# A change to a kernel

A Trainium2 kernel in raw Bass. Each change is traced through the code before it is run; then its result is given, and at the end why.

## The inputs

From the reference program:

~~~python
kernel_name = 'mk_pixart_seq_d2_seqx_r4_b3f794'
~~~

The reference program's inputs, by name, type and shape:

~~~text
x: float32 [2, 1024, 256]
cond_1024: float32 [2, 256]
ctx_1024: float32 [2, 154, 256]
L0_xcond_ln_gamma: float32 [256]
L0_xcond_ln_beta: float32 [256]
L0_xcond_Wq: float32 [256, 256]
L0_xcond_Wk: float32 [256, 256]
L0_xcond_Wv: float32 [256, 256]
L0_xcond_router_W: float32 [768, 3]
L0_xcond_router_b: float32 [3]
L0_xcond_e_w1: float32 [3, 768, 512]
L0_xcond_e_b1: float32 [3, 512]
L0_xcond_e_w2: float32 [3, 512, 256]
L0_xcond_e_b2: float32 [3, 256]
L0_xcond_gate_w1: float32 [768, 256]
L0_xcond_gate_b1: float32 [256]
L0_xcond_gate_w2: float32 [256, 256]
L0_xcond_gate_b2: float32 [256]
L0_xcond_out_w: float32 [256, 256]
L0_xcond_out_b: float32 [256]
L1_xcond_Wq: float32 [256, 256]
L1_xcond_bq: float32 [256]
L1_xcond_Wkv: float32 [256, 512]
L1_xcond_bkv: float32 [512]
L1_xcond_Wp: float32 [256, 256]
L1_xcond_bp: float32 [256]
L1_xcond_Wss_q: float32 [256, 512]
L1_xcond_bss_q: float32 [512]
L1_xcond_Wss_kv: float32 [256, 512]
L1_xcond_bss_kv: float32 [512]
~~~

## The kernel

This version passes the check below. Parts that the changes do not touch are left out, as marked.

~~~python
from contextlib import ExitStack
import concourse.bass as bass
from concourse import mybir
F32 = mybir.dt.float32
F32R = mybir.dt.float32r
ALU = mybir.AluOpType
ACT = mybir.ActivationFunctionType
AX = mybir.AxisListType
P = 128
BATCH, SEQ, D, CTX = 2, 1024, 256, 154
KC = D // P
TILE = 256
# ... lines 13 to 16 left out
EXPERTS, RH = 3, 512
ZCOLS = D + EXPERTS * RH
UCOLS = 256
NU = ZCOLS // UCOLS
HEADS, DH = 16, D // 16
PAIRS = HEADS // 2
GROUPS = HEADS // 4
PACKS = GROUPS // 2
STACK = 96
# ... lines 26 to 36 left out
LAST = NT - 1
NEXT = LAST - 1
# ... lines 39 to 41 left out
C_ID, C_HEAD, C_ROW, C_PAIR, C_GROUP, C_SIGN, C_LOW, C_SEL = 0, 128, 130, 134, 136, 141, 142, 143
C_VEC = 151
BCOLS = 16
# ... lines 45 to 51 left out
def shape_constants(np):
    c = np.zeros((P, NCONST), np.float32)
    row = np.arange(P)
# ... lines 55 to 69 left out
def packed(np, v):
# ... lines 71 to 78 left out
    hidden = np.concatenate([v["L0_xcond_gate_w1"]] + [v["L0_xcond_e_w1"][e] for e in range(EXPERTS)], axis=1)
# ... lines 80 to 93 left out
    proj = v["L1_xcond_Wp"].reshape(HEADS, DH, D)[heads].reshape(PACKS, 2, 4, DH, D).transpose(2, 1, 3, 0, 4)
# ... lines 95 to 98 left out
    bias = np.concatenate([v["L0_xcond_gate_b1"], v["L0_xcond_e_b1"].reshape(-1)])
# ... lines 100 to 106 left out
STEPS = {
# ... lines 108 to 164 left out
    "vector": {
# ... lines 166 to 191 left out
        "row": ["l"],
        "dup": ["d"],
        "sums": ["r"],
        "out": ["o"],
        "outl": ["l"],
        "proj": ["o"],
        "last": ["o"],
    },
    "gpsimd": {
# ... lines 201 to 208 left out
        "low": ["n"],
        "h": ["l"],
        "qn": ["rstd"],
        "sel": ["s"],
        "zero": ["h", "l0", "l1"],
        "bias": ["x"],
        "sum": ["s"],
    },
}
DELAY = {
    "tensor": {
        "norm": 1.4, "qx": 0.31, "prob": 1.4, "keyx": 0.3, "qx_last": 0.2,
    },
    "scalar": {
        "cv": -4.9, "ck": 0.3, "fold": 0.1, "vw": 0.54, "vt": 0.3, "w2": 0.6, "keyx": 0.6, "norm": 1.9, "att": 0.7,
        "logit": 1.7, "z": 0.81, "h": 0.3, "gate": 0.4, "qx": 0.4, "query": 0.1, "row": -0.4, "score": 0.2,
# ... lines 225 to 227 left out
    "vector": {
        "fold": -0.6, "vw": 0.6, "vt": 0.6, "w2": 0.6, "att": 0.2, "route": 0.4, "logit": 1.6, "z": 1, "evac": 0.5,
        "query": 0, "most": 0.43, "row": 0.4, "proj": 2.5, "last": -0.2, "key": 0.6, "mod": 0.1, "bq": -0.3, "cb": 0,
# ... lines 231 to 233 left out
    "gpsimd": {
        "h": 0.6, "ln": 0.86, "qn": -0.2, "low": 0.9, "keyn": 1.2, "split": 2.1,
    },
    "sync": {
        "query": 13.4, "row": -3.6, "proj": 1.5, "last": -2.1, "key": -0.9, "place": 11.3, "query_last": 3.7,
# ... lines 239 to 241 left out
LOOP = 2 * NU
AGAIN = TPB - 1
FIRST = 5
PLAN = {
    "dup": (37.2, 49.2), "za": -0.4, "step": 1.99, "z": 0.38, "h": 1.5, "p": 3.3, "again": -6.4, "vw": -38.8,
    "ln": -5.7, "norm": 1.6, "low": 6.6, "att": 7.9, "prob": 9.1, "route": 12.3, "logit": 14.4, "res": 17.4,
    "qn": 18.4, "shift": 18.5, "xhat": 19.3, "qx": 19.54, "qlow": 20.1, "query": 20.7,
    "most": (22.11, 22.29, 23.89, 24.92, 26.01, 26.34, 27.35, 28.05), "row": (29.2, 30.6),
    "stack": (15.3, 16.8, 20.9, 23.1),
    "score": (32, 32.1, 32.1, 32.7, 33.5, 33.7, 34.2, 34.3, 34.3, 35.4, 35.5, 35.6),
    "value": (33.88, 34.18, 35.92, 35.93), "raw": (35.5, 36.9), "sum": 36.4, "sums": (38.1, 47.7),
    "out": (38.34, 56.69), "outl": (43.37, 97.85), "bias": 26.2, "proj": 43.6, "last": (16, 59.3), "reload": 45.3, "init": 5.2,
}
PLAN_OF = {
    0: {
        "most": (21.92, 23.13, 24.17, 24.59, 25.33, 27.11, 27.44, 28.14), "qlow": 19.3, "query": 19.9, "qn": 17.5,
        "h": 1.3, "qx": 18.7, "xhat": 18.2,
    },
    1: {
        "logit": 15.4, "z": 0.62, "ln": 0.2,
    },
    2: {
# ... lines 264 to 268 left out
    5: {
        "value": (33.8, 34.8, 35.8, 35.81),
    },
    6: {
        "init": 6.5, "score": (30.5, 30.6, 30.6, 31.3, 31.4, 31.6, 31.9, 31.9, 31.9, 32.5, 32.6, 33),
        "raw": (34.4, 34.5), "proj": 47.7, "most": (21.9, 22, 24.8, 25.8, 26.5, 27.3, 27.4, 28),
        "value": (31.83, 31.84, 34.15, 34.75), "norm": 1.79, "stack": (16.3, 16.7, 21.5, 21.9),
    },
    7: {
        "route": 13.2, "most": (19.2, 19.2, 19.3, 19.4, 19.4, 19.6, 20.3, 20.5), "init": 5.6, "sums": (28.4, 36), "bias": 21,
        "za": -0.73, "score": (22.06, 22.59, 22.73, 23.07, 23.16, 23.16, 23.63, 23.73, 24.03, 24.23, 24.34, 24.54),
        "outl": (33.4, 33.8), "row": (19.96, 21.53), "h": 1.2, "p": 3.5, "last": (39.5, 39.7), "query": 18.06,
        "xhat": 17.7, "value": (23.2, 23.5, 24.7, 25.8), "proj": 38, "logit": 14.9, "out": (27.3, 33.2),
        "raw": (23.1, 28.7), "qlow": 18, "qx": 17.62, "dup": (24.9, 28.7), "step": 1.96,
    },
}
SETUP = {
    "vw": (1.6, 3, 3.8, 4.5, 6.1, 7.7, 8.2), "vt": (0.8, 2, 2.9, 3.9, 7.1, 9.1, 10.7),
    "unit": (0.99, 2.23, 3.75, 4.08, 9.23, 9.4, 9.94), "w2": (7.4, 10.3, 11.1, 13, 14.2, 17.9), "norm": -0.3,
    "low": 1.7, "att": 2, "prob": 2.8, "route": 3.8, "logit": 4.75, "cb": 4.3, "bq": 12.2, "split": (8.74, 13.12),
    "keyn": (11.4, 12.5), "keyx": (12.4, 13.8), "key": (13.4, 17.8), "mod": (9.2, 9.6, 10.3, 10.6), "ck": 10.8,
    "fold": (0.6, 12), "late": (6.6, 14.9), "ln": -6.8, "silu": -0, "group": 1.1, "gsplit": 5.6, "setup2": -12,
    "bias1": -7.9,
    "fill": (120.23, 120.27, 120.77, 120.82, 121.09, 121.76, 121.98, 127.05, 127.63, 128.86, 129.54, 129.71, 131.45, 131.47),
    "sel": 114.7, "unstack": 105, "bias2": (26.4, 26.7), "zero": 102.7,
# ... lines 294 to 296 left out
def schedule():
    table = []
    def place(slot, *keys):
        for key in keys:
            table.append((slot, key))
    def plan(t, name):
        return PLAN_OF.get(t, {}).get(name, PLAN[name])
    for name in ("setup", "load", "warm"):
        place(-9, (name, 0))
    place(0, ("cv", 0), ("ck", 0), ("cv", 1))
    for name in ("ln", "silu", "group", "gsplit", "setup2", "bias1", "cb", "bq"):
        place(SETUP[name], (name, 0))
    for u in range(NU):
        place(SETUP["unit"][u], ("unit", u))
        place(SETUP["vw"][u], ("vw", 0, u))
        place(SETUP["vt"][u], ("vt", u))
    for name in ("norm", "low", "att", "prob", "route", "logit"):
        place(SETUP[name], (name, 0))
    for u in range(1, NU):
        place(SETUP["w2"][u - 1], ("w2", u))
    place(SETUP["ck"], ("ck", 1))
    for i in range(MODS):
        place(SETUP["mod"][i], ("mod", i))
    for i in range(2):
        for name in ("late", "split", "keyn", "keyx", "key", "fold"):
            place(SETUP[name][i], (name, i))
    for name in ("zero", "sel", "unstack"):
        place(SETUP[name], (name, 0))
    for i in range(2):
        place(SETUP["bias2"][i], ("bias2", i))
    for i in range(FILLS):
        place(SETUP["fill"][i], ("fill", i))
    for t in range(NT):
        at = FIRST + LOOP * t
        for u in range(NU):
            begin = at + u * plan(t, "step")
            for name in ("za", "z", "h", "p"):
                place(begin + plan(t, name), (name, t, u))
            if u == 0:
                place(begin + plan(t, "p"), ("gate", t))
            elif u % 2 == 0:
                place(begin + plan(t, "p"), ("evac", t, u // 2))
            if t == AGAIN:
                place(begin + plan(t, "again"), ("again", u))
                place(begin + plan(t, "vw"), ("vw", 1, u))
        if t:
            for name in ("ln", "norm", "low", "att", "prob", "route", "logit"):
                place(at - LOOP + plan(t, name), (name, t))
        for name in ("res", "qn", "shift", "xhat", "qx", "qlow", "query"):
            place(at + plan(t, name), (name, t))
        if t >= PLAIN:
            place(at + plan(t, "init"), ("init", t))
        for r in range(GROUPS):
            place(at + plan(t, "stack")[r], ("stack", t, r))
        for c in range(PAIRS):
            place(at + plan(t, "most")[c], ("most", t, 2 * c), ("most", t, 2 * c + 1))
        for w in range(SCORES):
            place(at + plan(t, "score")[w], ("score", t, w))
        for g in range(GROUPS):
            place(at + plan(t, "value")[g], ("value", t, g))
        for h in range(2):
            place(at + plan(t, "raw")[h], ("raw", t, h))
        if t < LAST:
# ... lines 360 to 366 stand in the diff
            for i in range(2):
                place(at + plan(t, "last")[i], ("last", i))
        elif t + SLOTS < NT:
            place(at + plan(t, "reload"), ("reload", t))
    return table
def order(engine):
    delays = DELAY[engine]
    def delay(key):
        return delays.get(f"{key[0]}_last" if key[1] == LAST else key[0], delays.get(key[0], 0.0))
    placed = [(slot + delay(key), key) for slot, key in schedule()]
# ... lines 377 to 383 stand in the diff
    "init": lambda t: t - PLAIN,
    "evac": lambda t, j: EXPERTS * t + j - 1, "most": lambda t, u: NSUB * PAIRS * t + u,
    "score": lambda t, w: SCORES * t + w, "value": lambda t, g: GROUPS * t + g,
    "raw": lambda t, h: 2 * t + h,
}
def ring_users():
    users = [key for key in order("tensor") if key[0] in ("most", "row", "score") or key[0:2] == ("vw", 1)]
    return {key: (n % MRING, users[n - MRING] if n >= MRING else None) for n, key in enumerate(users)}
def build(nc, a, out):
    with ExitStack() as ctx:
        def sem(name):
            return ctx.enter_context(nc.semaphore(name))
# ... lines 396 to 400 left out
        S = psum("score_banks", [P, MRING, 512])
        V0 = psum("value_bank", [P, 512])
        def halves(bank):
            return bank.rearrange("p (k n) -> p k n", k=2)
        at = [(nc.sbuf_base + 63) // 64 * 64]
        def put(name, shape, dt=F32, offset=None):
# ... lines 407 to 409 left out
            o = at[0] if offset is None else offset
            if offset is None:
                at[0] += (size + 31) // 32 * 32
# ... lines 413 to 422 left out
        CN = put("constants", [P, NCONST])
# ... lines 424 to 430 left out
        weights_at = at[0]
# ... lines 432 to 436 left out
        experts_at = at[0]
# ... lines 438 to 458 left out
        BQ = put("query_bias", [P, KC, BATCH])
# ... lines 460 to 474 left out
        PR = put("router_probs", [P, 2, NSUB, EXPERTS])
# ... lines 476 to 514 left out
        GWR, CBF, CBH, _ = run(hidden_at, [("gate_out_raw", [P, KC, D], F32), ("second_bias_full", [P, D], F32),
                                           ("second_bias_high", [P, D], F32R)])
        BR, BRH, BRL, _ = run(high_at, [("hidden_bias", [ZCOLS // BCOLS, BCOLS], F32), ("hidden_bias_high", [ZCOLS // BCOLS, BCOLS], F32R),
# ... lines 518 to 527 left out
        SD, AH, AL, PK, _ = out_buffers(exps_at, "")
        SDL, AHL, ALL, PKL, _ = out_buffers(weights_at, "last_")
# ... lines 530 to 532 left out
        QSL, RAWL, spare = run(experts_at, [
# ... lines 534 to 538 left out
        NMS, SELT, SELB, after = run(weights_at + 2 * 4 * KC * ZCOLS + 4 * ZCOLS, [
            ("max_halves", [MROWS, 2, TILE], F32R), ("head_rows_of_tails", [MROWS, PAIRS // 2, P], F32R), ("head_rows", [MROWS, PAIRS], F32R)])
# ... lines 541 to 544 left out
        XH2, KX, K1, after = run(R1, [("x_hat2", [P, 2, D], F32), ("ctx_mod_T", [P, KC, 224], F32),
                                      ("keys1", [P, KC, KCOLS], F32)])
        keep = R1 + 3 * 4 * KC * TILE
        assert after <= keep
        KMH, KML, VTM, after = run(keep, [("keys1_high", [P, KC, 2, CTX], F32R), ("keys1_low", [P, KC, 2, CTX], F32R),
                                          ("tail_values", [P, D], F32)])
        assert after <= exps_at
        WPR = put("proj_w_raw", [P, PACKS, D], offset=exps_at)
        at[0] = max(end1, end2)
        setup_at = at[0]
        CXL = put("context_tokens", [P, BATCH, 2, D])
        QL = put("queries_low", [P, KC, TILE], F32R, offset=at[0])
        WQR = put("query_w_raw", [P, KC, D])
        XH1 = put("x_hat1", [P, NSUB, D], offset=R1 + 2 * 4 * KC * TILE)
        BP, NMH, NML, _ = run(setup_at, [("proj_bias", [P, D], F32), ("max_high", [HEADS, TILE], F32R),
                                         ("max_low", [HEADS, TILE], F32R)])
        bias_at = at[0]
        BV = put("value_bias_row", [P, D])
        PP = put("pair_rows", [KROWS, 2, CTX], F32R)
        BX = put("expert_bias", [P, 2, D], offset=bias_at)
        BX3 = put("expert_bias3", [P, D], offset=columns_at)
        steps_of = {}
        def step_sem(engine, stage):
            made = sem(f"{engine}_{stage}")
# ... lines 569 to 580 left out
        (vector_setup, vector_bias1, vector_fold, vector_vw, vector_vt, vector_w2, vector_cb, vector_silu,
         vector_group, vector_mod, vector_bq, vector_keyn, vector_key, vector_ln, vector_att, vector_prob,
         vector_route, vector_logit, vector_z, vector_init, vector_evac, vector_res, vector_qn, vector_qlow,
         vector_query, vector_most, vector_row, vector_dup, vector_sums, vector_out, vector_outl, vector_proj,
# ... lines 585 to 589 left out
        vector_results = sem("vector_results")
        small_loaded = sem("small_loaded")
        fold_loaded = [sem(f"fold{u}_loaded") for u in range(1, NU)]
        gate_w_loaded = sem("gate_w_loaded")
        first_loaded = [sem(f"first{i}_loaded") for i in range(3)]
        bias_placed = sem("bias_placed")
        x_loaded = [sem(f"x_slot{i}_loaded") for i in range(SLOTS)]
        unit_loaded = [sem(f"unit_ring{i}_loaded") for i in range(URING)]
        hidden_bias_loaded = sem("hidden_bias_loaded")
        out_w_loaded = sem("out_w_loaded")
        broadcasts_loaded = sem("broadcasts_loaded")
        modulation_w_loaded = sem("modulation_w_loaded")
        kv_w_loaded = sem("kv_w_loaded")
        context_tokens_loaded = sem("context_tokens_loaded")
        value_b_loaded = sem("value_b_loaded")
        query_w_loaded = sem("query_w_loaded")
        proj_w_loaded = sem("proj_w_loaded")
        again_loaded = [sem(f"again_ring{i}_loaded") for i in range(2)]
        keys_placed = [sem(f"keys{b}_placed") for b in range(BATCH)]
        pair_placed = [sem(f"query_pairs{r}_placed") for r in range(GROUPS)]
# ... lines 610 to 615 stand in the diff
                return INSTANCE[key[0]](*key[1:])
            return key[1]
        def upto(semaphore, key, step):
            names = steps_of[id(semaphore)]
            return instance(key) * len(names) + names.index(step) + 1
        ring_of = ring_users()
        class Count:
            n = 0
            def one(self):
                self.n += 1
                return 1
# ... lines 627 to 641 left out
        def raw(ap):
            return ap.bitcast(F32)
# ... lines 644 to 651 left out
        def out_tiles(t):
            if t < NEXT:
                return SD, AH, AL, PK
            return (SDN, AHN, ALN, PKN) if t == NEXT else (SDL, AHL, ALL, PKL)
        own_rows, other_rows = CN[:, C_HEAD:C_HEAD + 1], CN[:, C_HEAD + 1:C_HEAD + 2]
        def parity(ap, heads, o, dims):
            return ap.rearrange(heads, q=PACKS, o=2, **dims)[:, :, o]
        def raw_of(t):
            return RAWL if t == LAST else RAW
# ... lines 661 to 664 left out
        def proj_bank(t, s):
            if t == LAST:
                return Z[:, s, 0:D]
            return (H if t == NEXT else V0)[:, D * s:D * s + D]
# ... lines 669 to 672 left out
        def tail_bank(u):
            return (S[:, 2, :], O, V0)[u] if u < 3 else S[:, 2, :]
# ... lines 675 to 678 left out
        def _(sp):
# ... lines 680 to 687 left out
            def load(key):
# ... lines 689 to 696 left out
                for i, part in enumerate((BRH, BRL)):
                    for b in range(BATCH):
                        row = STACK + 2 + i
                        sp.dma_start(raw(VWD[row:row + 1, b, :]), raw(part[:, :])).then_inc(bias_placed, 16)
# ... lines 701 to 758 left out
            def row(key):
# ... lines 760 to 763 left out
                high, low, rows = row_source(t, h)
# ... lines 765 to 778 left out
            def proj(key):
# ... lines 780 to 793 left out
                    sp.wait_ge(tensor_key, upto(tensor_key, ("key", 1), "vt"))
                sp.dma_start(WS[:, u % 2, :, :], a["units"][u, :, KC:2 * KC, :]).then_inc(again_loaded[u % 2], 16)
            def reload(key):
# ... lines 797 to 804 left out
        def _(act):
# ... lines 806 to 850 left out
            def w2(key):
                u = key[1]
                act.wait_ge(tensor_w2, upto(tensor_w2, key, "m"))
                nc.scalar.mul(W2h[:, 2 * (u - 1):2 * u, :], halves(V0[:, :]), 0.25).then_inc(scalar_w2, 1)
            def split(key):
                high, full, loaded = ((WQh, WQR, query_w_loaded), (WPh, WPR, proj_w_loaded))[key[1]]
                act.wait_ge(loaded, 16)
                nc.scalar.copy(high[:, :, :], full[:, :, :]).then_inc(scalar_split, 1)
            def expert_bias(key):
                i = key[1]
                act.wait_ge(tensor_bias2, upto(tensor_bias2, key, "m"))
                if i:
                    nc.scalar.copy(BX3[:, :], V0[:, 0:D]).then_inc(scalar_bias2, 1)
# ... lines 864 to 866 left out
                nc.scalar.copy(BX[:, :, :], halves(V0[:, :])).then_inc(scalar_bias2, 1)
            def keyx(key):
# ... lines 869 to 873 left out
                for m in range(KC):
                    nc.scalar.activation(KX[:, m, 0:CTX], S[:, 0, 160 * m:160 * m + CTX], ACT.Identity,
                                         scale=MOD[:, 4 + m, b:b + 1], bias=MOD[:, 6 + m, b:b + 1])
                    nc.scalar.activation(KX[:, m, CTX:CTX + TAIL], S[:, 0, 160 * m + P:160 * m + CTX], ACT.Identity,
                                         scale=MOD[:, 4 + m, b:b + 1], bias=MOD[:, 6 + m, b:b + 1]).then_inc(scalar_keyx, 1)
            def norm(key):
                t = key[1]
                act.wait_ge(tensor_norm, upto(tensor_norm, key, "t"))
                if t:
                    act.wait_ge(gpsimd_low, upto(gpsimd_low, ("low", t - 1), "n"))
                for m in range(KC):
                    nc.scalar.activation(NXf[:, m, :], H[:, TILE * m:TILE * m + TILE], ACT.Identity, scale=GAM[:, m:m + 1],
                                         bias=BET[:, m:m + 1]).then_inc(scalar_norm, 1)
            def low(key):
# ... lines 888 to 912 left out
            def hidden(key):
# ... lines 914 to 923 left out
            def high(key):
# ... lines 925 to 936 left out
            def x_hat(key):
                t = key[1]
                act.wait_ge(vector_qn, upto(vector_qn, ("qn", t), "shift"))
# ... lines 940 to 945 left out
                for s in range(NSUB):
                    last = nc.scalar.activation(XH1[:, s, :], X[:, t % SLOTS, s, :], ACT.Identity, scale=RS1[:, s:s + 1],
                                                bias=SF1[:, s:s + 1])
                last.then_inc(scalar_xhat, 1)
            def qx(key):
# ... lines 951 to 953 left out
                for m in range(KC):
                    nc.scalar.mul(XQh[:, m, :], H[:, TILE * m:TILE * m + TILE], MOD[:, m, b:b + 1]).then_inc(scalar_qx, 1)
            def query(key):
# ... lines 957 to 964 left out
                for f in range(KC):
                    nc.scalar.activation(QH[:, f, :], H[:, TILE * f:TILE * f + TILE], ACT.Identity,
                                         bias=BQ[:, f, b:b + 1]).then_inc(scalar_query, 1)
            def row(key):
                t, h = key[1:]
                act.wait_ge(tensor_row, upto(tensor_row, key, "m"))
                high, _, rows = row_source(t, h)
                if t == LAST:
                    act.wait_ge(gpsimd_sel, upto(gpsimd_sel, ("sel", 0), "s"))
                elif t:
                    act.wait_ge(maxima_placed, 16 * 4 * t)
                nc.scalar.mul(high, S[0:rows, ring_of[key][0], 0:TILE], -1.0).then_inc(scalar_row, 1)
            def score(key):
                t, w = key[1:]
                if w >= ERING:
                    act.wait_ge(tensor_value, upto(tensor_value, ("value", t, (w - ERING) // 3), "v"))
                elif t == LAST:
                    act.wait_ge(tensor_value, upto(tensor_value, ("value", NEXT, GROUPS - 1), "v"))
                elif t:
                    act.wait_ge(tensor_proj, upto(tensor_proj, ("proj", t - 1), "o"))
                act.wait_ge(tensor_score, upto(tensor_score, key, "s"))
                nc.scalar.activation(E[:, w % ERING, :], S[:, ring_of[key][0], :], ACT.Exp).then_inc(scalar_score, 1)
            def raws(key):
                t, h = key[1:]
                act.wait_ge(tensor_value, upto(tensor_value, ("value", t, 2 * h + 1), "v"))
                if t == LAST:
                    act.wait_ge(tensor_p, upto(tensor_p, ("p", LAST, NU - 1), "p"))
# ... lines 992 to 997 stand in the diff
                g = packs_of(t, h)
                act.wait_ge(vector_out, upto(vector_out, key, "o"))
                nc.scalar.copy(out_tiles(t)[1][:, g, :], out_tiles(t)[3][:, g, :]).then_inc(scalar_out, 1)
            parts = {"setup": setup, "silu": silu, "cv": context_v, "ck": context_k, "fold": fold, "gsplit": gate_split, "unit": unit, "vw": context_w, "vt": context_tail,
                     "w2": w2, "split": split, "bias2": expert_bias, "keyx": keyx, "norm": norm, "low": low, "att": att, "route": route, "logit": logit,
                     "z": hidden, "h": high, "gate": gate, "xhat": x_hat, "qx": qx, "query": query, "row": row,
                     "score": score, "raw": raws, "out": outs}
# ... lines 1005 to 1008 left out
        def _(dve):
            v = nc.vector
            results = Count()
            def statistics(own_sem, key, chunks, stats, mean_var, source):
                for s, rows in chunks:
                    v.bn_stats(stats[0:rows, s, :], source(s)[0:rows, :]).then_inc(vector_results, results.one())
                dve.wait_ge(vector_results, results.n)
                for s, rows in chunks:
                    v.bn_aggr(mean_var[0:rows, s, :], stats[0:rows, s, :]).then_inc(vector_results, results.one())
                dve.wait_ge(vector_results, results.n)
                v.tensor_scalar(mean_var[:, :, 1], mean_var[:, :, 1], EPS, None, ALU.add).then_inc(own_sem, 1)
            tokens = [(s, P) for s in range(NSUB)]
            def split_low(dst, full, high):
                return v.tensor_tensor(dst, full, raw(high), ALU.subtract)
# ... lines 1023 to 1028 left out
            def hidden_bias(key):
                dve.wait_ge(hidden_bias_loaded, 16)
                v.tensor_copy(BRH[:, :], BR[:, :]).then_inc(vector_results, results.one())
                dve.wait_ge(vector_results, results.n)
                split_low(BRL[:, :], BR[:, :], BRH[:, :]).then_inc(vector_bias1, 1)
            def silu(key):
                dve.wait_ge(scalar_silu, upto(scalar_silu, key, "tc"))
                v.scalar_tensor_tensor(out=COT[:, :, :], in0=TC[:, :, :], scalar=1.0, in1=CO[:, :, :],
                                       op0=ALU.add, op1=ALU.mult).then_inc(vector_silu, 1)
            def groups(key):
# ... lines 1039 to 1044 left out
                v.tensor_scalar(scales, scales, 1.0, None, ALU.add)
# ... lines 1046 to 1049 left out
            def mod(key):
# ... lines 1051 to 1054 left out
                v.scalar_tensor_tensor(out=MOD[:, m, :], in0=S[:, i % 2, 0:2 * BATCH].rearrange("p (m b) -> p m b", m=2),
                                       scalar=0.5, in1=BSS[:, m].unsqueeze(2).to_broadcast([P, 2, BATCH]),
                                       op0=ALU.mult, op1=ALU.add).then_inc(vector_mod, 1)
            def query_bias(key):
# ... lines 1059 to 1062 left out
                v.tensor_tensor(BQ[:, :, :], S[:, 1, 0:KC * BATCH].rearrange("p (f b) -> p f b", f=KC),
                                BQ0[:, :].unsqueeze(2).to_broadcast([P, KC, BATCH]), ALU.add).then_inc(vector_bq, 1)
            def fold(key):
# ... lines 1066 to 1072 left out
                v.tensor_copy(VRF[0:STACK, 1, 0:EXPERTS], S[0:STACK, 0, 4:4 + EXPERTS]).then_inc(vector_results, results.one())
                dve.wait_ge(vector_results, results.n)
                v.tensor_copy(VRC[:, b, :, 0:4], VRF[:, :, :]).then_inc(vector_results, results.one())
                dve.wait_ge(vector_results, results.n)
                split_low(VRC[:, b, 0, 4:8], VRF[:, 0, :], VRC[:, b, 0, 0:4])
                split_low(VRC[64:STACK, b, 1, 0:4], VRF[64:STACK, 1, :], VRC[64:STACK, b, 1, 0:4]).then_inc(vector_fold, 1)
                v.tensor_tensor(RC[:, b, :], S[:, 0, 8:8 + EXPERTS], RB[:, :], ALU.add).then_inc(vector_fold, 1)
# ... lines 1080 to 1093 left out
            def w2(key):
                u = key[1]
                dve.wait_ge(scalar_w2, upto(scalar_w2, key, "h"))
                v.scalar_tensor_tensor(out=W2l[:, 2 * (u - 1):2 * u, :], in0=halves(V0[:, :]), scalar=0.25,
                                       in1=raw(W2h[:, 2 * (u - 1):2 * u, :]), op0=ALU.mult, op1=ALU.subtract).then_inc(vector_w2, 1)
            def bias_out(key):
# ... lines 1100 to 1103 left out
                last.then_inc(vector_results, results.one())
                dve.wait_ge(vector_results, results.n)
                v.tensor_copy(CBH[:, :], CBF[:, :]).then_inc(vector_results, results.one())
                dve.wait_ge(vector_results, results.n)
                v.scalar_tensor_tensor(out=CB[:, :], in0=raw(CBH[:, :]), scalar=CN[:, C_HEAD:C_HEAD + 1], in1=CBF[:, :],
                                       op0=ALU.mult, op1=ALU.subtract).then_inc(vector_cb, 1)
# ... lines 1110 to 1117 left out
            def pair_keys(key):
# ... lines 1119 to 1154 left out
                v.tensor_tensor(VTM[:, :], S[:, 2, D:2 * D], BV[:, :], ALU.add).then_inc(vector_results, results.one())
                dve.wait_ge(vector_results, results.n)
# ... lines 1157 to 1168 left out
            def att(key):
# ... lines 1170 to 1176 left out
                v.tensor_tensor(LG[:, :, :], bank[:, :, CTX:CTX + EXPERTS],
                                RC[:, b, :].unsqueeze(1).to_broadcast([P, NSUB, EXPERTS]), ALU.add).then_inc(vector_att, 1)
# ... lines 1179 to 1187 left out
            def logit(key):
# ... lines 1189 to 1192 left out
                v.tensor_tensor(LG[:, :, :], LG[:, :, :], parts_of[:, 1, :, 0:EXPERTS], ALU.add).then_inc(vector_results, results.one())
                dve.wait_ge(vector_results, results.n)
                v.tensor_tensor(LG[:, :, :], LG[:, :, :], parts_of[:, 0, :, 0:EXPERTS], ALU.add).then_inc(vector_logit, 1)
# ... lines 1196 to 1198 left out
                v.reciprocal(RT[:, 2, :], RT[:, 1, :]).then_inc(vector_results, results.one())
                dve.wait_ge(vector_results, results.n)
# ... lines 1201 to 1203 left out
            def hidden(key):
                t, u = key[1:]
                dve.wait_ge(scalar_z, upto(scalar_z, key, "t"))
                v.scalar_tensor_tensor(out=TB[:, ring(t, u), :], in0=TB[:, ring(t, u), :], scalar=1.0,
                                       in1=Z[:, hidden_bank(t, u), :], op0=ALU.add, op1=ALU.mult).then_inc(vector_z, 1)
            def init(key):
# ... lines 1210 to 1213 left out
                for e in range(EXPERTS):
                    if e:
                        dve.wait_ge(vector_results, results.n)
                    for s in range(NSUB):
                        p, bias = PR[:, t % 2, s, e:e + 1], BX[:, e, :] if e < 2 else BX3[:, :]
# ... lines 1219 to 1223 left out
                    if e < EXPERTS - 1:
                        last.then_inc(vector_results, results.one())
                last.then_inc(vector_init, 1)
            def evac(key):
                t, j = key[1:]
                dve.wait_ge(tensor_p, upto(tensor_p, ("p", t, 2 * j), "p"))
                if j == 1 and t >= PLAIN:
                    dve.wait_ge(vector_init, upto(vector_init, ("init", t), "b"))
                elif j == 1:
# ... lines 1233 to 1235 left out
                for s in range(NSUB):
                    bank, p = O[:, D * s:D * s + D], PR[:, t % 2, s, j - 1:j]
                    if j == 1 and t < PLAIN:
                        last = v.tensor_scalar(ACC[:, s, :], bank, p, None, ALU.mult)
                    else:
                        last = v.scalar_tensor_tensor(out=ACC[:, s, :], in0=bank, scalar=p, in1=ACC[:, s, :],
                                                      op0=ALU.mult, op1=ALU.add)
                last.then_inc(vector_evac, 1)
            def res(key):
# ... lines 1245 to 1247 left out
                v.scalar_tensor_tensor(out=ACC[:, :, :], in0=G[:, :, :], scalar=1.0, in1=ACC[:, :, :],
                                       op0=ALU.add, op1=ALU.mult).then_inc(vector_res, 1)
                dve.wait_ge(vector_res, upto(vector_res, key, "u"))
                v.tensor_tensor(X[:, t % SLOTS, :, :], ACC[:, :, :], X[:, t % SLOTS, :, :], ALU.add).then_inc(vector_res, 1)
            def qn(key):
# ... lines 1253 to 1255 left out
            def shift(key):
                t = key[1]
                dve.wait_ge(gpsimd_qn, upto(gpsimd_qn, ("qn", t), "rstd"))
                v.scalar_tensor_tensor(out=SF1[:, :], in0=MV1[:, :, 0], scalar=-1.0, in1=RS1[:, :],
                                       op0=ALU.mult, op1=ALU.mult).then_inc(vector_qn, 1)
            def qlow(key):
                t = key[1]
                b = t // TPB
                dve.wait_ge(scalar_qx, upto(scalar_qx, ("qx", t), "x1"))
                for m in range(KC):
                    v.scalar_tensor_tensor(out=XQl[:, m, :], in0=H[:, TILE * m:TILE * m + TILE], scalar=MOD[:, m, b:b + 1],
                                           in1=raw(XQh[:, m, :]), op0=ALU.mult, op1=ALU.subtract).then_inc(vector_qlow, 1)
            def query(key):
# ... lines 1269 to 1271 left out
                for f in range(KC):
                    v.scalar_tensor_tensor(out=QL[:, f, :], in0=H[:, TILE * f:TILE * f + TILE], scalar=BQ[:, f, b:b + 1],
                                           in1=raw(QH[:, f, :]), op0=ALU.add, op1=ALU.subtract).then_inc(vector_query, 1)
            def most(key):
# ... lines 1276 to 1278 left out
                first, step = (c, PAIRS) if t < LAST else (8 * (c // 4) + c % 4, 4)
                v.tensor_reduce(MX[:, s, first:first + step + 1:step], S[:, ring_of[key][0], 0:2 * CTX].rearrange("p (j n) -> p j n", j=2),
                                AX.X, ALU.max).then_inc(vector_most, 1)
            def row(key):
                t, h = key[1:]
                high, low, rows = row_source(t, h)
                dve.wait_ge(scalar_row, upto(scalar_row, key, "h"))
                v.scalar_tensor_tensor(out=low, in0=S[0:rows, ring_of[key][0], 0:TILE], scalar=-1.0, in1=raw(high),
                                       op0=ALU.mult, op1=ALU.subtract).then_inc(vector_row, 1)
# ... lines 1288 to 1294 stand in the diff
                    dve.wait_ge(gpsimd_sum, upto(gpsimd_sum, ("sum", t), "s"))
                    even, odd = (out_tiles(t)[0][:, o, :] for o in range(2))
                v.tensor_scalar(total[:, :], even, other_rows, None, ALU.mult).then_inc(vector_results, results.one())
                dve.wait_ge(vector_results, results.n)
                v.scalar_tensor_tensor(out=total[:, :], in0=odd, scalar=own_rows, in1=total[:, :],
                                       op0=ALU.mult, op1=ALU.add).then_inc(vector_results, results.one())
                dve.wait_ge(vector_results, results.n)
                v.reciprocal(total[:, :], total[:, :]).then_inc(vector_sums, 1)
            def dup(key):
                t, h = key[1:]
                g = packs_of(t, h)
                packed = out_tiles(t)[3][:, g, :]
                both = raw_of(t)[:, :, :].rearrange("p (q o) n -> p q o n", o=2)[:, g]
                dve.wait_ge(scalar_raw, upto(scalar_raw, ("raw", t, 1 if t < LAST else h), "v"))
                if t == NEXT:
                    dve.wait_ge(tensor_z, upto(tensor_z, ("z", LAST, NU - 1), "z"))
                v.tensor_scalar(packed, both[:, :, 0, :], own_rows, None, ALU.mult).then_inc(vector_results, results.one())
                dve.wait_ge(vector_results, results.n)
                v.scalar_tensor_tensor(out=packed, in0=both[:, :, 1, :], scalar=other_rows, in1=packed,
                                       op0=ALU.mult, op1=ALU.add).then_inc(vector_dup, 1)
            def outs(key):
                t, h = key[1:]
# ... lines 1317 to 1323 stand in the diff
                dve.wait_ge(vector_results, results.n)
                v.tensor_tensor(packed[:, g, :], packed[:, g, :], spread[:, g, :], ALU.mult).then_inc(vector_out, 1)
            def outs_low(key):
                t, h = key[1:]
                g = packs_of(t, h)
                _, high, low_, packed = out_tiles(t)
                dve.wait_ge(scalar_out, upto(scalar_out, key, "h"))
                split_low(low_[:, g, :], packed[:, g, :], high[:, g, :]).then_inc(vector_outl, 1)
            def last_add(key):
                i = key[1]
                dve.wait_ge(tensor_last, upto(tensor_last, key, "o"))
                dve.wait_ge(gpsimd_bias, upto(gpsimd_bias, ("bias", LAST), "x"))
                v.tensor_tensor(X[:, LAST % SLOTS, i, :], X[:, LAST % SLOTS, i, :], proj_bank(LAST, i),
                                ALU.add).then_inc(vector_last, 1)
            def proj(key):
                t = key[1]
                dve.wait_ge(tensor_proj, upto(tensor_proj, key, "o"))
                dve.wait_ge(gpsimd_bias, upto(gpsimd_bias, key, "x"))
                v.tensor_tensor(X[:, t % SLOTS, :, :], X[:, t % SLOTS, :, :], halves((H if t == NEXT else V0)[:, :]), ALU.add).then_inc(vector_proj, 1)
            parts = {"setup": setup, "bias1": hidden_bias, "silu": silu, "group": groups, "fold": fold,
                     "vw": context_w, "vt": context_tail, "w2": w2, "cb": bias_out, "mod": mod, "bq": query_bias, "keyn": keyn, "key": pair_keys, "ln": ln,
                     "att": att, "prob": prob, "route": route, "logit": logit, "z": hidden, "init": init, "evac": evac,
                     "res": res, "qn": qn, "shift": shift, "qlow": qlow, "query": query, "most": most, "row": row, "dup": dup, "outl": outs_low, "sums": sums,
                     "out": outs, "proj": proj, "last": last_add}
# ... lines 1348 to 1351 left out
        def _(pool):
# ... lines 1353 to 1371 left out
            def unit(key):
                u = key[1]
                pool.wait_ge(scalar_unit, upto(scalar_unit, key, "h"))
                nc.gpsimd.tensor_tensor(WNl[:, :, unit_columns(u)], U[:, u % URING, 0:KC, :],
                                        raw(WNh[:, :, unit_columns(u)]), ALU.subtract).then_inc(gpsimd_unit, 1)
            def gate_split(key):
                pool.wait_ge(scalar_gsplit, upto(scalar_gsplit, key, "h"))
                nc.gpsimd.tensor_tensor(GWl[:, :, :], GWR[:, :, :], raw(GWh[:, :, :]), ALU.subtract).then_inc(gpsimd_gsplit, 1)
            def keyn(key):
# ... lines 1381 to 1389 left out
                for s, rows in ((0, P), (1, TAIL)):
                    last = nc.gpsimd.tensor_scalar(XH2[0:rows, s, :], CXL[0:rows, b, s, :], MV2[0:rows, s, 0:1], RS2[0:rows, s:s + 1],
                                                   ALU.subtract, ALU.mult)
# ... lines 1393 to 1395 left out
            def qn(key):
                rstd(key, vector_qn, gpsimd_qn, RS1[:, :], MV1[:, :, 1])
            def zeros(key):
# ... lines 1399 to 1405 left out
                pool.wait_ge(gpsimd_low, upto(gpsimd_low, ("low", LAST), "n"))
                p.memset(raw(LKL[1][:, :, :]), 0.0).then_inc(gpsimd_zero, 1)
            def select(key):
# ... lines 1409 to 1417 left out
            def low(key):
                t = key[1]
                pool.wait_ge(scalar_low, upto(scalar_low, key, "n"))
                nc.gpsimd.tensor_tensor(NXl[:, t % 2, :, :], NXf[:, :, :], raw(NXh[:, t % 2, :, :]), ALU.subtract).then_inc(gpsimd_low, 1)
            def hidden(key):
# ... lines 1423 to 1427 left out
                nc.gpsimd.tensor_tensor(SL[:, ring(t, u), :], TB[:, ring(t, u), :], raw(SH[:, ring(t, u), :]),
                                        ALU.subtract).then_inc(gpsimd_h, 1)
            def norm(key):
# ... lines 1431 to 1436 left out
                for s in range(NSUB):
                    last = nc.gpsimd.tensor_scalar(XH0[:, s, :], X[:, t % SLOTS, s, :], MV0[:, s, 0:1], RS0[:, s:s + 1],
                                                   ALU.subtract, ALU.mult)
                last.then_inc(gpsimd_norm, 1)
            def prob(key):
# ... lines 1442 to 1448 left out
                nc.gpsimd.tensor_tensor(PB[:, :, 0:P], EB[:, :, 0:P], scale.to_broadcast([P, NSUB, P]), ALU.mult)
                nc.gpsimd.tensor_tensor(PB[:, :, P:P + STACK].rearrange("p s (j n) -> p s j n", j=3)[:, :, :, 0:TAIL],
                                        EB[:, :, P:CTX].unsqueeze(2).to_broadcast([P, NSUB, 3, TAIL]),
                                        scale.unsqueeze(3).to_broadcast([P, NSUB, 3, TAIL]), ALU.mult).then_inc(gpsimd_prob, 1)
            def split(key):
                low_, full, high = ((WQl, WQR, WQh), (WPl, WPR, WPh))[key[1]]
                pool.wait_ge(scalar_split, upto(scalar_split, key, "h"))
                nc.gpsimd.tensor_tensor(low_[:, :, :], full[:, :, :], raw(high[:, :, :]), ALU.subtract).then_inc(gpsimd_split, 1)
            def projection_bias(key):
# ... lines 1458 to 1461 left out
                x = X[:, t % SLOTS, :, :]
                nc.gpsimd.tensor_tensor(x, x, BP[:, :].unsqueeze(1).to_broadcast([P, NSUB, D]), ALU.add).then_inc(gpsimd_bias, 1)
            def sums(key):
                t = key[1]
                pool.wait_ge(scalar_raw, upto(scalar_raw, ("raw", t, 1), "v"))
                if t:
                    pool.wait_ge(vector_out, upto(vector_out, ("out", t - 1, 0), "o"))
                if t == NEXT:
# ... lines 1470 to 1477 stand in the diff
        @block.tensor
        def _(pe):
            mm = nc.tensor.matmul
            def exact(out_, left, right, start, stop, skip=False):
                (lh, ll), (rh, rl) = left, right
                mm(out_, lh, rh, start=start, stop=False, skip_group_check=skip)
                mm(out_, ll, rh, start=False, stop=False, skip_group_check=skip)
                return mm(out_, lh, rl, start=False, stop=stop, skip_group_check=skip)
# ... lines 1486 to 1494 left out
            def warm_up(key):
                pe.wait_ge(vector_setup, upto(vector_setup, ("setup", 0), "zero"))
                for _ in range(WARM):
# ... lines 1498 to 1571 left out
            def bias_out(key):
# ... lines 1573 to 1575 left out
                plain(V0[:, 0:D], [(B2G[:, k, :], OW[:, k, :]) for k in range(KC)]).then_inc(tensor_cb, 1)
# ... lines 1577 to 1683 left out
            def hidden_first(key):
                t, u = key[1:]
                g = NU * t + u
                if u == 0:
                    pe.wait_ge(gpsimd_low, upto(gpsimd_low, ("low", t), "n"))
# ... lines 1689 to 1703 left out
            def hidden(key):
# ... lines 1705 to 1734 left out
            def qx(key):
# ... lines 1736 to 1747 left out
            def query(key):
                t = key[1]
                pe.wait_ge(vector_qlow, upto(vector_qlow, ("qlow", t), "x1"))
# ... lines 1751 to 1793 left out
            def row(key):
# ... lines 1795 to 1801 left out
            def score(key):
# ... lines 1803 to 1805 left out
                if t == LAST:
                    if w % (SCORES // 2) == 0:
                        pe.wait_ge(vector_row, upto(vector_row, ("row", LAST, w // (SCORES // 2)), "l"))
                    if i == 0:
                        pe.wait_ge(pair_placed[g], 16 * 3 * (t + 1))
                elif w == 0:
# ... lines 1812 to 1826 left out
            def value(key):
# ... lines 1828 to 1830 left out
                if g == 0:
                    if t == LAST:
                        pe.wait_ge(scalar_raw, upto(scalar_raw, ("raw", NEXT, 1), "v"))
                    elif t:
                        pe.wait_ge(vector_proj, upto(vector_proj, ("proj", t - 1), "o"))
                    else:
                        pe.wait_ge(scalar_bias2, upto(scalar_bias2, ("bias2", 1), "b"))
                elif g == 2:
                    pe.wait_ge(scalar_raw, upto(scalar_raw, ("raw", t, 0), "v"))
                w = 3 * g
                for i in range(4):
                    mm(V0[32 * i:32 * i + 32, TILE * (g % 2):TILE * (g % 2) + TILE], VA[b][:, 4 * g + i, :],
                       E[:, (w + i // 2) % ERING, TILE * (i % 2):TILE * (i % 2) + TILE], start=True, stop=False)
                for i in range(4):
                    last = mm(V0[32 * i:32 * i + 32, TILE * (g % 2):TILE * (g % 2) + TILE], VT[b][:, 4 * g + i, :],
                              E[:, (w + 2) % ERING, TILE * (i // 2):TILE * (i // 2) + TILE], start=False, stop=True)
                last.then_inc(tensor_value, 1)
            def proj_part(t, s, packs):
                _, high, low_, _ = out_tiles(t)
                c = slice(P * s, P * s + P)
                for p in packs:
                    last = exact(proj_bank(t, s), (high[:, p, c], low_[:, p, c]), (WPh[:, p, :], WPl[:, p, :]), p == 0, p == PACKS - 1)
# ... lines 1853 to 1860 stand in the diff
                    pe.wait_ge(gpsimd_split, upto(gpsimd_split, ("split", 1), "l"))
                for s in range(NSUB):
                    last = proj_part(t, s, range(PACKS))
                last.then_inc(tensor_proj, 1)
            def lead(key):
                t = key[1]
                pe.wait_ge(vector_outl, upto(vector_outl, ("outl", t, 0), "l"))
                for s in range(NSUB):
                    proj_part(t, s, range(1))
            def last_proj(key):
                s = key[1]
                if s == 0:
                    pe.wait_ge(vector_outl, upto(vector_outl, ("outl", LAST, 1), "l"))
                proj_part(LAST, s, range(1, PACKS)).then_inc(tensor_last, 1)
            def fill(key):
                if key[1] == 0:
                    pe.wait_ge(vector_evac, upto(vector_evac, ("evac", LAST, EXPERTS), "o"))
                for _ in range(4):
                    mm(O[:, 0:TILE], WPh[:, 0, 0:P], WPh[:, 0, :], start=True, stop=True)
            parts = {"warm": warm_up, "fill": fill, "cv": context_v, "ck": context_k, "fold": fold, "vw": context_w, "vt": context_tail, "w2": w2, "cb": bias_out, "mod": mod, "bq": query_bias,
                     "keyx": keyx, "key": pair_keys, "bias2": expert_bias, "norm": norm, "att": att, "prob": prob, "logit": logit,
                     "za": hidden_first, "z": hidden, "p": second, "qx": qx, "query": query, "most": most, "row": row,
                     "score": score, "value": value, "proj": proj, "lead": lead, "last": last_proj}
# ... lines 1884 to 1886 left out
def kernel(**inputs):
# ... lines 1888 to 1892 left out
    for name, value in packed(np, inputs).items():
        arrays[name] = np.ascontiguousarray(value)
# ... lines 1895 to 1898 left out
    return r.results[0]["out"]
~~~

## The check

Each version is built for the chip and then run in the instruction-level simulator with its race detector on. The run must end, and the outputs must be finite and agree with the reference within bounds. A version can fail by a data race, a semaphore race, a deadlock, NaN or inf, wrong values, a read of memory that it has not written, or a refusal by the build. The simulator fills memory that was never written with NaN and refuses most reads of bytes that still belong to an earlier tile.

## Change 1, to the kernel above

~~~diff
--- before.py
+++ after.py
@@ -360,7 +360,12 @@
             place(at + plan(t, "sum"), ("sum", t))
         for h in range(parts_of(t)):
             for name in ("row", "dup", "sums", "out", "outl"):
-                place(at + plan(t, name)[h], (name, t, h))
+                here = name
+                if name == "dup" and (t, h) == (LAST, 1):
+                    here = "pack"
+                elif name == "outl" and t == NEXT:
+                    here = "nextl"
+                place(at + plan(t, name)[h], (here, t, h))
         place(at + plan(t, "bias"), ("bias", t))
         place(at + plan(t, "proj"), ("proj" if t < LAST else "lead", t))
         if t == LAST:
@@ -377,7 +382,7 @@
     placed.sort(key=lambda item: item[0])
     return [key for _, key in placed]
 INSTANCE = {
-    "row": lambda t, h: t + h, "sums": lambda t, h: t + h, "dup": lambda t, h: t + h, "out": lambda t, h: t + h, "outl": lambda t, h: t + h,
+    "row": lambda t, h: t + h, "sums": lambda t, h: t + h, "dup": lambda t, h: t + h, "out": lambda t, h: t + h, "outl": lambda t, h: t + h - (t > NEXT),
     "lead": lambda t: 0,
     "vw": lambda b, u: NU * b + u, "w2": lambda u: u - 1,
     "z": lambda t, u: NU * t + u, "h": lambda t, u: NU * t + u, "p": lambda t, u: NU * t + u,
@@ -610,6 +615,8 @@
         maxima_placed = sem("maxima_placed")
         last_keys_placed = sem("last_keys_placed")
         proj_b_loaded = sem("proj_b_loaded")
+        next_low_made = sem("next_low_made")
+        last_packed = sem("last_packed")
         stored = sem("stored")
         def instance(key):
             if key[0] in INSTANCE:
@@ -992,6 +999,10 @@
                 elif t:
                     act.wait_ge(vector_dup, upto(vector_dup, ("dup", t - 1, 0), "d"))
                     act.wait_ge(gpsimd_sum, upto(gpsimd_sum, ("sum", t - 1), "s"))
+                if (t, h) == (LAST, 1):
+                    nc.scalar.mul(RAWL[:, 2, :], V0[:, 0:TILE], own_rows)
+                    nc.scalar.mul(RAWL[:, 3, :], V0[:, TILE:2 * TILE], other_rows).then_inc(scalar_raw, 1)
+                    return
                 nc.scalar.copy(raw_of(t)[:, 2 * h:2 * h + 2, :], halves(V0[:, :])).then_inc(scalar_raw, 1)
             def outs(key):
                 t, h = key[1:]
@@ -1288,7 +1299,10 @@
             def sums(key):
                 t, h = key[1:]
                 total = sums_of(t, h)
-                if t == LAST:
+                if t == LAST and h:
+                    dve.wait_ge(tensor_value, upto(tensor_value, ("value", t, 2 * h + 1), "v"))
+                    even, odd = V0[:, 0:TILE], V0[:, TILE:2 * TILE]
+                elif t == LAST:
                     dve.wait_ge(scalar_raw, upto(scalar_raw, ("raw", t, h), "v"))
                     even, odd = RAWL[:, 2 * h, :], RAWL[:, 2 * h + 1, :]
                 else:
@@ -1317,7 +1331,10 @@
                 g = packs_of(t, h)
                 spread, _, _, packed = out_tiles(t)
                 dve.wait_ge(vector_sums, upto(vector_sums, key, "r"))
-                dve.wait_ge(vector_dup, upto(vector_dup, key, "d"))
+                if t == LAST and h:
+                    dve.wait_ge(last_packed, 1)
+                else:
+                    dve.wait_ge(vector_dup, upto(vector_dup, key, "d"))
                 for i in range(g.start, g.stop):
                     v.stream_shuffle(spread[:, i, :], sums_of(t, h)[:, :], [sum_row(2 * i)] * DH + [sum_row(2 * i + 1)] * DH).then_inc(
                         vector_results, results.one())
@@ -1470,8 +1487,16 @@
                     pool.wait_ge(tensor_z, upto(tensor_z, ("z", LAST, NU - 1), "z"))
                 both = out_tiles(t)[0]
                 nc.gpsimd.tensor_tensor(both[:, :, :], RAW[:, 0:2, :], RAW[:, 2:4, :], ALU.add).then_inc(gpsimd_sum, 1)
+            def last_pack(key):
+                pool.wait_ge(scalar_raw, upto(scalar_raw, ("raw", LAST, 1), "v"))
+                nc.gpsimd.tensor_tensor(PKL[:, 1, :], RAWL[:, 2, :], RAWL[:, 3, :], ALU.add).then_inc(last_packed, 1)
+            def next_low(key):
+                pool.wait_ge(scalar_out, upto(scalar_out, ("out", NEXT, 0), "h"))
+                _, high, low_, packed = out_tiles(NEXT)
+                nc.gpsimd.tensor_tensor(low_[:, :, :], packed[:, :, :], raw(high[:, :, :]), ALU.subtract).then_inc(next_low_made, 1)
             parts = {"setup2": setup_values, "gsplit": gate_split, "unit": unit, "split": split, "keyn": keyn, "ln": ln, "norm": norm, "prob": prob,
-                     "low": low, "h": hidden, "qn": qn, "zero": zeros, "sel": select, "bias": projection_bias, "sum": sums}
+                     "low": low, "h": hidden, "qn": qn, "zero": zeros, "sel": select, "bias": projection_bias, "sum": sums,
+                     "pack": last_pack, "nextl": next_low}
             for key in order("gpsimd"):
                 if key[0] in parts:
                     parts[key[0]](key)
@@ -1853,8 +1878,10 @@
                 return last
             def proj(key):
                 t = key[1]
-                pe.wait_ge(vector_outl, upto(vector_outl, ("outl", t, 0), "l"))
-                if t == NEXT:
+                if t < NEXT:
+                    pe.wait_ge(vector_outl, upto(vector_outl, ("outl", t, 0), "l"))
+                else:
+                    pe.wait_ge(next_low_made, 1)
                     pe.wait_ge(scalar_query, upto(scalar_query, ("query", LAST), "q1"))
                     pe.wait_ge(vector_query, upto(vector_query, ("query", LAST), "q1"))
                 if t == 0:
~~~

### Trace

1. The hunks in order.
- `schedule`: key ("dup", LAST, 1) becomes "pack"; ("outl", NEXT, h) becomes "nextl".
- `INSTANCE["outl"]`: one less for t > NEXT.
- New semaphores `next_low_made`, `last_packed`.
- ScalarE `raws` for (LAST, 1): two `nc.scalar.mul` from PSUM bank `V0` into `RAWL[:, 2]` and `RAWL[:, 3]` with pointer scalars; one `scalar_raw` increment.
- VectorE `sums` for (LAST, 1): waits on `tensor_value`, reads `V0[:, 0:256]` and `V0[:, 256:512]` instead of `RAWL`.
- VectorE `outs` for (LAST, 1): waits on `last_packed` instead of `vector_dup`.
- GpSimd `last_pack` writes `PKL[:, 1, :]`; `next_low` writes `ALN` from `PKN` and `AHN`.
- TensorE `proj`: for t = NEXT waits on `next_low_made`.

2. Numbers. BATCH × SEQ / TILE = 2 × 1024 / 256 = 8 tiles, and `PLAN_OF` runs to 7, so LAST = 7, NEXT = 6. GROUPS = 4, PACKS = 2. `parts_of` is left out; the index `t + h` and the key (LAST, 1) fit one part for t < 7 and two for t = 7. `V0 = psum("value_bank", [P, 512])`: 512 fp32 values, 2 KiB per partition, one bank on all 128 partitions. `STEPS` gives "outl", "dup", "sums" and "out" one step each, so `upto` is instance + 1.

3. Does `vector_outl` still count right? VectorE's `parts` has no "nextl", so increments come from t = 0..5 (values 1..6), (7,0) (7) and (7,1) (8). `proj` at t = 0 waits for 1, at t = 5 for 6. `lead` waits for 7 + 0 − 1 + 1 = 7, and `last_proj` for 7 + 1 − 1 + 1 = 8. Each value is reached by the instruction meant.

4. Does `vector_dup` still count right? Increments: t = 0..6 give 1..7, (7,0) gives 8; 9 is no longer reached. `raws` waits on ("dup", t − 1, 0) for t = 1..6, values 1..6. `outs` (7,0) waits for 8; `outs` (7,1), which wanted 9, now waits on `last_packed`. No printed wait asks for 9.

5. Who writes `V0` for the second half of tile 7? `value` g = 2 writes `V0[:, 0:256]` after `pe.wait_ge(scalar_raw, upto(..., ("raw", t, 0), "v"))`, value 2·7 + 0 + 1 = 15; g = 3 writes `V0[:, 256:512]`. `last.then_inc(tensor_value, 1)` brings the count to 4·7 + 3 + 1 = 32 if the TensorE step list, which is left out, has one name. Call that value W.

6. Who reads `V0` after W? ScalarE `raws` (7,1): `act.wait_ge(tensor_value, upto(tensor_value, ("value", t, 2 * h + 1), "v"))` is W, followed by a wait on `tensor_p` for ("p", 7, 6). Then come the two muls, the second raising `scalar_raw` to 16. VectorE `sums` (7,1): `dve.wait_ge(tensor_value, ...)` on the same W, then `v.tensor_scalar(total, even, other_rows, ...)` reads `V0[:, 0:256]` and `scalar_tensor_tensor(in0=odd, ...)` reads `V0[:, 256:512]`. Both readers are ordered after TensorE's writes.

7. Are the two readers ordered against each other? Before the change `sums` waited on `scalar_raw` 16 and never touched `V0`. That wait now sits in the `elif` branch, which (7,1) skips. An order could only come from an earlier wait on one of the queues. Tile 7 starts at 5 + 14·7 = 103 (NU = 1792/256 = 7, LOOP = 14). Plan slots from that start: dup (7,0) 24.9, out (7,0) 27.3, sums (7,0) 28.4, raw (7,1) 28.7, out (7,1) 33.2, outl (7,0) 33.4, sums (7,1) 36. These raw slots put out (7,0) before sums (7,0), although out waits on `vector_sums` 8 on the same queue. The passing code does not hang, so delays in the left-out `DELAY` lines move "sums" at least 2.8 ahead of "out" for LAST. The exact queue order cannot be formed.

8. Which VectorE waits could imply `scalar_raw` 16? The removed `dup` (7,1) waited for it directly: `("raw", t, 1 if t < LAST else h)`. That wait goes with the renaming, as GpSimd now takes the key. `outs` (7,1) waits on `last_packed`, which implies 16, but it first waits on `vector_sums` 9, so it follows `sums` (7,1) on the queue. `dup` (7,0) and `sums` (7,0) wait for 15 only. `outs_low` (7,0) waits on `scalar_out` for ("out", 7, 0); it would carry the order only if ScalarE queued raw (7,1) before out (7,0) and VectorE queued outl (7,0) before sums (7,1). Step 7 puts sums (7,1) at or before out (7,1), at raw slot 33.2, while outl (7,0) has 33.4, and ScalarE's out (7,0) at 27.3 precedes raw (7,1) at 28.7. The printed slots go against both conditions; the unseen delays could shift them.

9. The reverse order: does ScalarE wait for VectorE's reads? `raws` (7,1) holds only TensorE waits. ScalarE `outs` (7,1) waits on `vector_out` 9, which needs `last_packed`, which needs the muls; it comes after them. So no printed wait separates ScalarE's and VectorE's reads of bank `V0`, and both are released by the same increment W. The Trainium skill, "PSUM — Partial Sum Buffer", states that two engines on one bank and quadrant at once collide, a ScalarE read with a VectorE read included, even on disjoint columns. This is a bank conflict.

10. Values. Old `dup`: raw[2]·`own_rows` + raw[3]·`other_rows`. New: `RAWL[:, 2]` = V0 low half · `own_rows`, `RAWL[:, 3]` = high half · `other_rows`, summed by `last_pack` into `PKL[:, 1, :]`: the same. `sums` needs the unscaled halves and takes them from `V0`, which held what the copy used to copy. Arithmetic is unchanged.

11. Operands. Each VectorE instruction has one PSUM tensor input; `total` and the pointer scalars come from SBUF. `nc.scalar.mul` with a pointer and a PSUM source has the form of `qx`, with a [P, 1] fp32 scale. GpSimd touches only SBUF (`RAWL`, `PKL`, `PKN`, `AHN`, `ALN`), and its subtract mirrors `low`. The first mul carries no increment; the second writes other bytes, and ScalarE's queue is strict FIFO according to the same skill page, so 16 covers both.

12. `next_low`. It waits on `scalar_out` 7, after ScalarE's copy into `AHN`, which waited on `vector_out` 7, after the last write of `PKN`. `proj` (6) reads `ALN` after `next_low_made` 1. On the GpSimd queue nextl sits at 89 + 43.37 = 132.37 and pack at 131.7. Pack needs `value` (7,3), slot 128.8, while `proj` (6), slot 136.7, needs nextl. With those slots TensorE reaches the value matmuls first, so no cycle forms. `fill` writes `O` and the last projection writes `Z`, so `V0` has no printed writer after W.

13. Weighing. Counts, values and operands hold. The fault is the pair of unordered reads of `V0` by ScalarE and VectorE in tile 7, half 1; a deadlock from the GpSimd order is only remotely possible. Unseen delays might supply an indirect order, but the printed lines give none, so the race detector is expected to report a PSUM bank conflict.

Verdict before the run: it fails with a data race (chance of passing: 27 in 100).

### Result

The version failed with a data race.

~~~text
PsumBankConflict: PSUM bank conflict (core 0): Activation READ(value_bank) and the earlier DVE READ(value_bank) both use PSUM bank 7, partitions 0-31, and nothing orders them: the earlier instruction is DVE instruction #712 and engine Activation is only synchronized with DVE instructions through #704.
Prior Instruction I-2999 : DVE TensorScalarPtr wait:S[tensor_value]>=32 out=[dt.float32@last_sums_158_set:[[256, 128], [1, 256]]] in=[dt.float32@value_bank_set:[[512, 128], [1, 256]], dt.float32@constants_49_set+129:[[199, 128], [1, 1]]] op0=AluOpType.mult reverse0=False op1=AluOpType.bypass reverse1=False apply_transpose=False is_tensor_scalar_addr=False is_scalar_tensor_tensor=False is_tensor_tensor_scan=False negate_second_output=False  update:S[vector_results]++1
Current Instruction I-1662 : ACT Activation wait:S[tensor_p]>=56 out=[dt.float32@last_outs_and_sums_151_set+512:[[1024, 128], [1, 256]]] in=[dt.float32@value_bank_set:[[512, 128], [1, 256]], 0, dt.float32@constants_49_set+128:[[199, 128], [1, 1]], 0] func=ActivationFunctionType.Identity 
~~~

## Trying a fix

Step 9 found it. DVE #712, waiting for `tensor_value` 32, is the first read in `sums` (7,1). The Activation, waiting for `tensor_p` 56, is the first mul in `raws`. Its order reaches only DVE #704. VectorE must again wait for `scalar_raw` 16.

~~~diff
--- before.py
+++ after.py
@@ -1302,4 +1302,5 @@
                 if t == LAST and h:
                     dve.wait_ge(tensor_value, upto(tensor_value, ("value", t, 2 * h + 1), "v"))
+                    dve.wait_ge(scalar_raw, upto(scalar_raw, ("raw", t, h), "v"))
                     even, odd = V0[:, 0:TILE], V0[:, TILE:2 * TILE]
                 elif t == LAST:
~~~

The second mul raises `scalar_raw` to 16, so both ScalarE reads of `V0` end before either VectorE read. The original `sums` held this wait at the same queue place. The first mul depended on DVE only through #704, so holding #712 should close no cycle. GpSimd packing and the `V0` source stay. The remaining risk is a fault hidden later, in `pack`, `nextl` or the final projection, where removed waits may have carried an order. Chance of passing: 86 in 100.

The patched version failed with a data race.

~~~text
RaceCondition: Single-core race (core 0)
READ(last_outs_high_142) without proper synchronization with prior op WRITE(last_outs_high_142) which is Activation instruction #455, but this READ is only synchronized with Activation instructions through #454.
Prior Instruction I-1665 : ACT TensorCopy wait:S[vector_out]>=8 out=[dt.float32r@last_outs_high_142_set:[[512, 128], [1, 256]]] in=[dt.float32@last_outs_packed_144_set:[[512, 128], [1, 256]]]  update:S[scalar_out]++1
Current Instruction I-3011 : DVE TensorTensor wait:S[scalar_out]>=7 out=[dt.float32r@last_outs_low_143_set:[[512, 128], [1, 256]]] in=[dt.float32@last_outs_packed_144_set:[[512, 128], [1, 256]], dt.float32@last_outs_high_142_set:[[512, 128], [1, 256]]] op=AluOpType.subtract  update:S[vector_outl]++1
~~~

### A second try, on top of the first

The first fault is gone, and another that it hid now shows. DVE `outs_low` (7,0) reads `last_outs_high_142`, waiting for `scalar_out` 7. The write is ACT #455, the `outs` copy (7,0) after `vector_out` 8. That copy raises `scalar_out` to 7 + 0 + 1 = 8. The wait uses `upto(scalar_out, key, "h")` with an "outl" key. The change lowered `INSTANCE["outl"]` by one for t > NEXT, which is right for `vector_outl`, as tile 6 no longer counts there, but `scalar_out` still counts tile 6. So 6 + 1 = 7 releases the read one copy early, and half 1 waits for 8 where 9 is due. The wait must take the "out" index. Restoring `INSTANCE["outl"]` would give `lead` and `last_proj` the counts 8 and 9, and `vector_outl` ends at 8. `next_low` already names the "out" key.

~~~diff
--- before.py
+++ after.py
@@ -1346,5 +1346,5 @@
                 g = packs_of(t, h)
                 _, high, low_, packed = out_tiles(t)
-                dve.wait_ge(scalar_out, upto(scalar_out, key, "h"))
+                dve.wait_ge(scalar_out, upto(scalar_out, ("out", t, h), "h"))
                 split_low(low_[:, g, :], packed[:, g, :], high[:, g, :]).then_inc(vector_outl, 1)
             def last_add(key):
~~~

For t below 6 the count stays t + 1; for tile 7 it becomes 8 and 9, each raised by the copy whose output is read. The kernel before the change waited for the same values at the same queue places, so a new cycle is unlikely. Counts on `vector_outl` stay 7 and 8 for `lead` and `last_proj`. What remains is a lost indirect order around `last_packed` or `next_low_made`, likely small. Chance of passing: 88 in 100.

The patched version passed the check.

The last run confirms both waits together. The first hunk also ran without the second, and the second was never tested alone. Nothing was run on a chip. The patch cures both faults. It gives up part of the change: `sums` for (LAST, 1) waits again for ScalarE's muls. "VectorE must again wait for `scalar_raw` 16" is false as a must: ScalarE waiting for VectorE's second read would order the pair too.

## Why change 1 failed

The deciding rule comes from the message and the Trainium skill, "PSUM — Partial Sum Buffer": two engines must not use one bank and quadrant at once, read against read included. On a chip, overlapping reads raise `PSUM_COLLISION` and mostly return wrong data (not run). Before the change `sums` read `RAWL` after its wait on `scalar_raw`, so it stayed off the bank that ScalarE's copy read.

The second fault has its own rule: `upto` turns the key it is given into a count for whichever semaphore it is given, so the key must have the same instance as the one that the raising engine counts by. Before the change `INSTANCE["outl"]` and `INSTANCE["out"]` were both `t + h`, and passing an "outl" key with `scalar_out` gave the right count. Once `next_low` took tile 6, the two indexes differ for t = 7.

The trace in hindsight. Step 9 decided the first fault: no wait separates the ScalarE and VectorE reads of `V0`. The message confirms W = 32 from step 5 and shows that no indirect order covered the pair, the doubt of steps 8 and 13.

Step 8 is false at "`outs_low` (7,0) waits on `scalar_out` for ("out", 7, 0)". Its key is ("outl", 7, 0), instance 7 + 0 − 1 = 6, and the second message shows the wait at 7. Step 13's "Counts, values and operands hold" is false for that count. Step 3 recounted the lowered index for `vector_outl` alone.

Steps 2 and 5 rested on left-out definitions, steps 7 and 8 on left-out delays.

To carry over. When a read moves from an SBUF copy to the PSUM bank itself, list every other engine that may touch the same quadrants of that bank, readers included, and find the waits that order each pair, directly or through others. When an `INSTANCE` formula changes, recount every `upto` call that passes that key, on every semaphore.
